# A change to a kernel

A Trainium2 kernel in raw Bass. Each change is traced through the code before it is run; then its result is given, and at the end why.

## The inputs

From the reference program:

~~~python
kernel_name = 'mk_gnn_preln_d2_gnn_r8_15b216'
~~~

The reference program's inputs, by name, type and shape:

~~~text
x: float32 [12500, 128]
src: int32 [400000]
dst: int32 [400000]
edge_attr_64: float32 [400000, 64]
edge_type_8: int32 [400000]
edge_weight1: float32 [400000, 1]
L0_gnn_We1: float32 [320, 32]
L0_gnn_be1: float32 [32]
L0_gnn_We2: float32 [32, 128]
L0_gnn_be2: float32 [128]
L0_gnn_Wn1: float32 [256, 64]
L0_gnn_bn1: float32 [64]
L0_gnn_Wn2: float32 [64, 128]
L0_gnn_bn2: float32 [128]
L1_gnn_W: float32 [8, 128, 128]
L1_gnn_b: float32 [8, 128]
~~~

## The kernel

This version passes the check below. Parts that the changes do not touch are left out, as marked.

~~~python
import concourse.bass as bass
from concourse import mybir
from contextlib import ExitStack
def gnn_two_layers(nc, x, src_t, dst_t, etype_t, weight_t, dst_c, edge_cols,
                   we1, be1, we2, be2, wn1, bn1, wn2, bn2, w_rel, b_rel, out):
    f32, bf16, i32, u32 = mybir.dt.float32, mybir.dt.bfloat16, mybir.dt.int32, mybir.dt.uint32
    ALU, ACT, AX = mybir.AluOpType, mybir.ActivationFunctionType, mybir.AxisListType
    ds = bass.ds
    P = 128
    NPAD, D = x.shape
    TPG = 7
    NG = NPAD // (P * TPG)
    NTILE = NG * TPG
    TC = 4
    CH = TC * P
    NCH = src_t.shape[1] // TC
    NROW = dst_c.shape[0]
    NPAIR = NCH // 2
    SL = 4
    W = 32
    EA = edge_cols.shape[1] // 2
    H1 = we2.shape[0]
    H2 = wn2.shape[0]
    QR = H1 + H2
    R = w_rel.shape[0]
    RANGE_AT = 4
    MAXPASS = (NPAD + W - 1) // W
    TOP = NPAD - W
    KEY = W + 2
    EPS = 1e-5
    SUP = 16
    NSUP = NCH // SUP
    FED_ROWS = P // SUP
    FED_AT = 13
    NQ = (NCH + SL - 1) // SL
    assert NG % 2 == 0 and NCH % 2 == 0 and NCH > 2 * SL and TC * H1 == P and 2 * H2 == P and 2 * EA == P and 3 * W <= P
    assert NQ % 2 == 0 and W == 32
    QP = max(q for q in range(1, P + 1) if NROW % q == 0)
    QC = NROW // QP
    p_tab = nc.dram_tensor("p_tab", [NPAD, H1], f32).ap()
    qr_tab = nc.dram_tensor("qr_tab", [NPAD, QR], f32).ap()
    h_tab = nc.dram_tensor("h_tab", [NPAD, D], f32).ap()
    base_d = nc.dram_tensor("base_d", [QP, QC], f32).ap()
    range_d = nc.dram_tensor("range_d", [QP, QC], f32).ap()
    ctx = ExitStack()
    with ctx:
        def sb(name, shape, dt=f32):
            return ctx.enter_context(nc.sbuf_tensor(name, shape, dt))
        def sem(name):
            return ctx.enter_context(nc.semaphore(name))
        def slot_sems(name, n=SL):
            return [sem(f"{name}{k}") for k in range(n)]
        w_node = sb("w_node", [P, P])
# ... lines 54 to 65 left out
        ident = sb("ident", [P, P])
# ... lines 67 to 82 left out
        base_i = sb("base_i", [P, NROW], i32)
# ... lines 84 to 91 left out
        PQ = 4
        assert QC * CH + NROW + 2 * TPG * P <= 2 * NCH * TC and 2 * TPG * P <= SL * TC * D
        pqr_late = late[:, QC * CH + NROW:QC * CH + NROW + 2 * TPG * P]
        HB = 4
# ... lines 96 to 104 left out
        def in_shared(n):
            nonlocal taken
            taken += n
            return shared[:, taken - n:taken]
        ea = [in_shared(TC * EA) for s in range(SL)]
        prow = [in_shared(TC * H1).rearrange("p (t o) -> p t o", o=H1) for s in range(SL)]
# ... lines 111 to 116 left out
        RW = R * W
        hot_rel = [shared[:, k * TC * RW:(k + 1) * TC * RW].rearrange("p (t n) -> p t n", n=RW) for k in range(2)]
        rel_sums = [h[k].rearrange("p j d -> p (j d)")[:, 0:2 * RW].rearrange("p (r c n) -> p r c n", r=R, c=2) for k in range(2)]
        et_w = [sb(f"et_w{s}", [P, TC, R]) for s in range(SL)]
        w_sums = [sb(f"w_sums{k}", [R, 2, W]) for k in range(2)]
        offset = [sb(f"offset{k}", [P, 2 * TC]) for k in range(2)]
        key = [sb(f"key{k}", [P, 2 * TC]) for k in range(2)]
        idx = [sb(f"idx{k}", [P, SL * TC], i32) for k in range(2)]
        qr_f = [sb(f"qr_f{s}", [3 * W, QR]) for s in range(SL)]
        qr_w = [sb(f"qr_w{s}", [3 * W, QR], bf16) for s in range(SL)]
        hot = [sb(f"hot{s}", [P, TC, W]) for s in range(SL)]
        hotT = [sb(f"hotT{s}", [3 * W, CH], bf16) for s in range(2)]
        h1_sb = sb("h1_sb", [P, P])
        h2_sb = sb("h2_sb", [P, 2 * P])
        tile_sums = sb("tile_sums", [P, D])
        fed_rows = h[2][:, 0:4, :].rearrange("p (k f) d -> p k f d", f=2)
        fed_ids = [h[3].rearrange("p j d -> p (j d)")[0:1, 2 * k * P:2 * (k + 1) * P].bitcast(i32) for k in range(2)]
        bank = [ctx.enter_context(nc.psum_tensor(f"bank{k}", [P, 512], f32)) for k in range(8)]
        ps_h1, ps_msg1, ps_h2, ps_msg2, ps_tiles, ps_agg = bank[0:6]
# ... lines 136 to 164 left out
        pass_step = sem("pass_step")
        idx_landed, ea_landed = slot_sems("idx_landed", 2), slot_sems("ea_landed")
        qr_landed, prow_landed = slot_sems("qr_landed"), slot_sems("prow_landed")
        dst_wide_landed = slot_sems("dst_wide_landed")
        h1_summed, h2_summed, hot_built = slot_sems("h1_summed"), slot_sems("h2_summed"), slot_sems("hot_built")
        split_hi, split_lo = slot_sems("split_hi"), slot_sems("split_lo")
        split_res, split_mid = sem("split_res"), sem("split_mid")
        msg1_summed, msg2_summed = sem("msg1_summed"), sem("msg2_summed")
        tiles_summed, chunk_summed = sem("tiles_summed"), sem("chunk_summed")
        h1_done, msg1_done, h2_done = sem("h1_done"), sem("msg1_done"), sem("h2_done")
        msg2_biased, msg2_done = sem("msg2_biased"), sem("msg2_done")
        tiles_copied, agg_added = sem("tiles_copied"), sem("agg_added")
        idx1_landed, rows_landed = slot_sems("idx1_landed", 2), slot_sems("rows_landed")
# ... lines 178 to 189 left out
        N_NODE_CONST = len(w_node_parts)
# ... lines 191 to 202 left out
        N_CONST = len(edge_consts)
        assert N_CONST <= 3 * (NG - 2)
        HALVES = ((0, 4), (4, TPG))
        SLOT_USES = [(NCH - s + SL - 1) // SL for s in range(SL)]
        HALF_USES = [(NPAIR + 1) // 2, NPAIR // 2]
        class Chunk:
            def __init__(self, m, quad, u):
                self.m, self.slot, q = m, u % SL, quad + u // SL
                self.quad = q
                self.i = q * SL + self.slot
                self.turn = m * SLOT_USES[self.slot] + q
                self.n = m * NCH + self.i
        class Pair:
            def __init__(self, m, quad, u):
                quad, self.half = quad + u // 2, u % 2
                self.chunks = [Chunk(m, quad, 2 * self.half + k) for k in range(2)]
                self.turn = m * HALF_USES[self.half] + quad
                self.other_turn = m * HALF_USES[1 - self.half] + quad + self.half
                self.n = m * NPAIR + 2 * quad + self.half
                self.m, self.quad = m, quad
                self.tiles = ds((quad * SL + 2 * self.half) * TC, 2 * TC)
        def paired(m_, eng, step):
            L = (NPAIR - 2) // 2
            at = lambda i, quad=0: Pair(m_, quad + i // 2, i % 2)
            step(at(0), None, at(1))
            with eng.Fori(0, L) as quad:
                for i in range(1, 3):
                    step(at(i, quad), at(i - 1, quad), at(i + 1, quad))
            for i in range(2 * L + 1, NPAIR):
                step(at(i), at(i - 1), at(i + 1) if i + 1 < NPAIR else None)
            step(None, at(NPAIR - 1), None)
        def group(t, g, n=1):
            return t[:, g * TPG:(g + n) * TPG, :]
        def banks_of(k, n):
            return bank[2 * (k % n)], bank[2 * (k % n) + 1]
        def tiles_of(ps, n):
            return ps[:, 0:n * P].rearrange("p (j d) -> p j d", d=P)
        def wait_if(eng, semaphore, count):
            if count > 0:
                eng.wait_ge(semaphore, count)
        def all_chunks(eng, m, step):
            with eng.Fori(0, NCH // SL) as quad:
                for u in range(SL):
                    step(Chunk(m, quad, u))
            for u in range(NCH % SL):
                step(Chunk(m, NCH // SL, u))
        def all_quads(eng, m, step):
            with eng.Fori(0, NQ // 2 - 1) as two:
                for k in range(2):
                    for u in range(SL):
                        step(Chunk(m, two * 2 + k, u), k, m * (NQ // 2) + two)
            for k in range(2):
                for u in range(min(SL, NCH - (NQ - 2 + k) * SL)):
                    step(Chunk(m, NQ - 2 + k, u), k, m * (NQ // 2) + (NQ // 2 - 1))
        assert NSUP % 2 == 0 and NCH == NSUP * SUP + FED_AT + 1 and 2 * SUP % (2 * SL) == 0
        LONE_USES = [NSUP // 2 + 1, NSUP // 2]
        class Lone:
            def __init__(self, m, two, half):
                self.m, self.half = m, half
                self.k = two * 2 + half
                self.turn = m * LONE_USES[half] + two
                self.ids_turn = m * (NSUP + 1) + self.k
        def superchunks(eng, m, step):
            with eng.Fori(0, NSUP // 2) as two:
                for half in range(2):
                    for u in range(SUP):
                        quad = (half * SUP + u) // SL
                        step(Chunk(m, two * (2 * SUP // SL) + quad, u % SL), u, quad % 2,
                             m * (NQ // 2) + two * (SUP // SL) + quad // 2, Lone(m, two, half), Lone(m, two + half, 1 - half))
            for u in range(NCH - NSUP * SUP):
                quad = NSUP * SUP // SL + u // SL
                step(Chunk(m, quad, u % SL), u, quad % 2, m * (NQ // 2) + quad // 2, Lone(m, NSUP // 2, 0), None)
        def tiles_gathered(c, u, lone):
            if c.slot != FED_AT % SL:
                return TC * c.turn + TC
            return (c.m * (TC * SLOT_USES[c.slot] - 2 * (NSUP + 1)) + lone.k * (TC * SUP // SL - 2)
                    + (TC * (u // SL + 1) - 2 * (u >= FED_AT)))
        def feed(eng, f, lone, piece, landed):
            _, at = nc.values_load_multi_w_load_instructions(
                fed_ids[lone.half][0:1, f * P + piece * FED_ROWS:f * P + (piece + 1) * FED_ROWS], engines=(eng.engine,),
                min_val=0, max_val=NPAD - 1, skip_runtime_bounds_check_because="a source node's number is below the number of nodes")
            for k, row in enumerate(at):
                p = piece * FED_ROWS + k
                eng.dma_start(fed_rows[p:p + 1, lone.half, f, :], h_tab[ds(row, 1), :]).then_inc(landed[lone.half], 16)
        def feed_step(eng, f, lead, u, lone, after, landed):
            first = FED_AT - lead - SUP + 1
            if u - first < SUP:
                feed(eng, f, lone, u - first, landed)
            elif after:
                if u == first + SUP:
                    eng.wait_ge(fed_ids_landed, 16 * after.ids_turn + 16)
                    hold(eng)
                feed(eng, f, after, u - first - SUP, landed)
        def feed_first(eng, f, lead, m, landed):
            eng.wait_ge(fed_ids_landed, 16 * Lone(m, 0, 0).ids_turn + 16)
            hold(eng)
            for piece in range(SUP - 1 - FED_AT + lead):
                feed(eng, f, Lone(m, 0, 0), piece, landed)
        def quads_after_first(eng, m, step):
            for k in range(2):
                for u in range(SL):
                    step(Chunk(m, k, u), k, k > 0)
            with eng.Fori(1, NQ // 2 - 1) as two:
                for k in range(2):
                    for u in range(SL):
                        step(Chunk(m, two * 2 + k, u), k, True)
            for k in range(2):
                for u in range(min(SL, NCH - (NQ - 2 + k) * SL)):
                    step(Chunk(m, NQ - 2 + k, u), k, True)
        def pipelined(m_, eng, step):
            L = (NCH - 3) // SL
            assert 2 + SL * L + 2 < NCH
            at = lambda i, quad=0: Chunk(m_, quad + i // SL, i % SL) if not isinstance(quad, int) or i < NCH else None
            step(at(0), None, None, at(1), at(2), at(3))
            step(at(1), at(0), None, at(2), at(3), at(4))
            with eng.Fori(0, L) as quad:
                for i in range(2, SL + 2):
                    step(*(at(k, quad) for k in (i, i - 1, i - 2, i + 1, i + 2, i + 3)))
            for i in range(2 + SL * L, NCH):
                step(*(at(k) for k in (i, i - 1, i - 2, i + 1, i + 2, i + 3)))
            step(None, at(NCH - 1), at(NCH - 2), None, None, None)
            step(None, None, at(NCH - 1), None, None, None)
        def all_free(eng, *semaphores):
            for semaphore in semaphores:
                eng.nop(nofuse=True).then_inc(semaphore, 1)
        def hold(eng):
            eng.nop(nofuse=True)
        def number_of_passes(eng):
            eng.wait_ge(passes_set, 1)
            return eng.value_load(passes_i[0:1, 0:1], min_val=1, max_val=MAXPASS)
        def window_start(eng, c):
            return eng.value_load(base_i[0:1, ds(c.i, 1)], min_val=0, max_val=TOP)
        def node_rows(t, group, n=1):
            return t[ds(group * (TPG * P), n * TPG * P), :].rearrange("(j p) d -> p j d", p=P)
        def wide(ap, n):
            p, a = ap.shape
            return ap.rearrange("p (a b) -> p a b", b=1).broadcast_to([p, a, n])
        def tiled(ap, n):
            p, a = ap.shape
            return ap.rearrange("p (b a) -> p b a", b=1).broadcast_to([p, n, a])
        @block.sync
        def _(sp):
            def load_x(g):
                sp.dma_start(group(res, g), node_rows(x, g)).then_inc(x_landed[g], 16)
            def load_idx(quad, k, landed):
                if isinstance(quad, int) and quad == NQ - 1:
                    n = NCH * TC - quad * SL * TC
                else:
                    n = SL * TC
                sp.dma_start(idx[k][:, 0:n], src_t[:, ds(quad * (SL * TC), n)]).then_inc(landed[k], 16)
            for g in range(2):
                load_x(g)
            for there, source in w_node_parts:
                sp.dma_start(there, source).then_inc(node_consts_landed, 16)
            for g in range(2, 5):
                load_x(g)
            sp.dma_start(dst_rows[:, :, :], dst_c.rearrange("(q k) e -> q k e", q=QP)).then_inc(dst_landed, 16)
            for g in range(5, NG):
                load_x(g)
            load_idx(0, 0, idx_landed)
            load_idx(1, 1, idx_landed)
            sp.dma_start(dst_f[:, :].bitcast(i32), dst_t).then_inc(dstf_landed, 16)
            sp.wait_ge(zeroed, 5)
            for g in range(NG):
                sp.wait_ge(pqr_copied, 2 * g + 2)
                sp.dma_start(node_rows(p_tab, g), pqr[g % PQ][:, :, 0:H1]).then_inc(p_stored[g % PQ], 16)
                sp.dma_start(node_rows(qr_tab, g), pqr[g % PQ][:, :, H1:P]).then_inc(p_stored[g % PQ], 16)
                if g == RANGE_AT - 2:
                    sp.wait_ge(range_set, 3)
# ... lines 372 to 377 left out
                for there, source in edge_consts[3 * g:3 * g + 3]:
                    sp.dma_start(there, source).then_inc(consts_landed, 16)
            passes = number_of_passes(sp)
            def tables_stored(eng):
                for k in range(PQ):
                    eng.wait_ge(p_stored[k], 32 * ((NG - k + PQ - 1) // PQ))
            def layer0_pass(m):
                sp.wait_ge(pass_ready, m + 1)
                hold(sp)
                def step(c, k, later):
                    s = c.slot
                    sp.wait_ge(h1_summed[s], c.turn + 1)
                    hold(sp)
                    sp.dma_start(ea[s][:, :], edge_cols[ds(c.i, 1), :, :].rearrange("c p n -> (c p) n")).then_inc(ea_landed[s], 16)
                    sp.wait_ge(hot_built[s], c.turn + 1)
                    hold(sp)
                    sp.dma_start(dst_wide[s], dst_c[ds(c.i, 1), :].rearrange("c e -> (c e)").partition_broadcast(3 * W))\
                      .then_inc(dst_wide_landed[s], 16)
                    if s == SL - 1 and later:
                        load_idx(c.quad + 1, 1 - k, idx_landed)
                    start = window_start(sp, c)
                    sp.wait_ge(split_hi[s], c.turn + 1)
                    hold(sp)
                    sp.dma_start(qr_f[s][:, :], qr_tab[ds(start, W), :].rearrange("(a w) o -> a w o", a=1).broadcast_to([3, W, QR]))\
                      .then_inc(qr_landed[s], 16)
                quads_after_first(sp, m, step)
                for s in range(SL):
                    sp.wait_ge(h1_summed[s], m * SLOT_USES[s] + SLOT_USES[s] + 1)
                    hold(sp)
                load_idx(0, 0, idx_landed)
                load_idx(1, 1, idx_landed)
            tables_stored(sp)
            with sp.Fori(0, passes) as m:
                layer0_pass(m)
            for k in range(2):
                sp.wait_ge(idx_landed[k], passes * (16 * NQ // 2) + 16)
                hold(sp)
            load_idx(0, 0, idx1_landed)
            sp.dma_start(et_key.bitcast(i32), etype_t).then_inc(ids_landed, 16)
            sp.dma_start(w_f, weight_t).then_inc(weight_landed, 16)
            for g in range(NG):
                sp.wait_ge(h_done, NG + g + 1)
                sp.dma_start(node_rows(h_tab, g), h[g % HB]).then_inc(h_stored[g % HB], 16)
            passes = number_of_passes(sp)
            passes = number_of_passes(sp)
            def load_ids(lone):
                sp.dma_start(fed_ids[lone.half], src_t[:, ds((lone.k * SUP + FED_AT) * TC, 2)].rearrange("p o -> o p"),
                             allow_slow_non_contiguous=True).then_inc(fed_ids_landed, 16)
            def layer1_pass(m):
                def step(c, u, k, two, lone, after):
                    if c.slot == 1 and not (after is None and u > NCH - NSUP * SUP - SL):
                        sp.wait_ge(rows_landed[0], 16 * TC * c.turn + 16 * TC)
                        hold(sp)
                        load_idx(c.quad + 1, 1 - k, idx1_landed)
                    if u == 5 and after:
                        load_ids(after)
                    feed_step(sp, 0, 0, u, lone, after, sp_row_landed)
# ... lines 435 to 453 left out
        def _(pool):
# ... lines 455 to 461 left out
            for k in range(3):
                pool.wait_ge(ramps_set, k + 2)
                pool.iota(row_i[k * W:(k + 1) * W, :], [[0, 1]], base=0, channel_multiplier=1).then_inc(ramps_set, 1)
            pool.wait_ge(ramps_set, 5)
            pool.memset(ident[:, :], 0.0).then_inc(ident_set, 1)
            pool.wait_ge(ident_set, 1)
            pool.affine_select(out=ident[:, :], in_=ident[:, :], compare_op=ALU.not_equal, fill=1.0, base=0,
                               pattern=[[-1, P]], channel_multiplier=1).then_inc(ident_set, 1)
            def gather(c, k, two, table, rows_of, used, idx_there, landed, tiles=range(TC)):
                s = c.slot
                pool.wait_ge(used[s], c.turn + 1)
                hold(pool)
                pool.wait_ge(idx_there[k], 16 * two + 16)
                hold(pool)
                for t in tiles:
                    pool.indirect_dma_start(
                        out=rows_of[s][:, t, :], out_offset=None, in_=table,
                        in_offset=bass.IndirectOffsetOnAxis(ap=idx[k][:, s * TC + t:s * TC + t + 1], axis=0),
                    ).then_inc(landed[s], 16)
            passes = number_of_passes(pool)
            for k in range(PQ):
                pool.wait_ge(p_stored[k], 32 * ((NG - k + PQ - 1) // PQ))
            with pool.Fori(0, passes) as m:
                all_quads(pool, m, lambda c, k, two: gather(c, k, two, p_tab, prow, h1_summed, idx_landed, prow_landed))
            for g in range(NG):
                pool.wait_ge(agg_transposed, 2 * g + 2)
                pool.memset(agg[:, g * TPG * P:(g + 1) * TPG * P], 0.0).then_inc(agg_cleared, 1)
            for k in range(HB):
                pool.wait_ge(h_stored[k], 16 * ((NG - k + HB - 1) // HB))
            passes = number_of_passes(pool)
            def step1(c, u, k, two, lone, after):
                gather(c, k, two, h_tab, rows, scattered, idx1_landed, rows_landed, range(2 if u == FED_AT else 0, TC))
            with pool.Fori(0, passes) as m:
                superchunks(pool, m, step1)
        @block.scalar
        def _(act):
            all_free(act, *sums_copied, *split_hi)
            def std_of(n, g):
                act.wait_ge(aggr_done, n + 1)
                act.activation(std[:, g * TPG:(g + 1) * TPG], mv[:, g * TPG:(g + 1) * TPG, 1], ACT.Sqrt, bias=eps_col[:, 0:1])\
                   .then_inc(std_done, 1)
            def normalise(n, g):
                act.wait_ge(shift_done, n + 1)
                for j in range(TPG):
                    at = g * TPG + j
                    ins = act.activation(h[g % HB][:, j, :], res[:, at, :], ACT.Relu, bias=shift[:, at:at + 1],
                                         scale=rstd[:, at:at + 1])
                ins.then_inc(h_done, 1)
            def copy_hT(g):
                for a, (t0, t1) in enumerate(HALVES):
                    act.wait_ge(h_transposed, 2 * g + a + 1)
                    act.activation(agg[:, (g * TPG + t0) * P:(g * TPG + t1) * P], banks_of(2 * g, 4)[a][:, 0:(t1 - t0) * P], ACT.Copy)\
                       .then_inc(hT_copied, 1)
# ... lines 515 to 529 left out
            def split_first(c):
                s = c.slot
                act.wait_ge(qr_landed[s], 16 * c.turn + 16)
                act.activation(ps_split[s], qr_f[s][0:2 * W, :], ACT.Copy)
                act.activation(qr_w[s][:, :], qr_f[s][:, :], ACT.Copy).then_inc(split_hi[s], 1)
            def split_second(c):
                act.wait_ge(split_res, c.n + 1)
                act.activation(qr_w[c.slot][0:2 * W, :], ps_split[c.slot], ACT.Copy).then_inc(split_mid, 1)
            def relu_h2(c):
                act.wait_ge(h2_summed[c.slot], c.turn + 2)
                act.activation(h2_sb[:, :], ps_h2[:, 0:2 * P], ACT.Relu, bias=bn1_col[:, 0:1]).then_inc(h2_done, 1)
            def copy_tile_sums(c):
                act.wait_ge(tiles_summed, c.n + 1)
                act.activation(tile_sums[:, :], ps_tiles[:, 0:D], ACT.Copy).then_inc(tiles_copied, 1)
            def relu_msg1(c):
                act.wait_ge(msg1_summed, c.n + 1)
                act.activation(msg1_sb[:, :], ps_msg1[:, :], ACT.Relu, bias=be2_col[:, 0:1]).then_inc(msg1_done, 1)
            def relu_msg2(c):
                act.wait_ge(msg2_biased, c.n + 1)
                act.activation(msg2_sb[:, :], msg2_sb[:, :], ACT.Relu).then_inc(msg2_done, 1)
            act.wait_ge(consts_landed, 16 * N_CONST)
            passes = number_of_passes(act)
            def step(c, before, before2, after, after2, after3):
                if before:
                    relu_h2(before)
                if before2:
                    copy_tile_sums(before2)
                if c:
                    relu_msg1(c)
                if before:
                    relu_msg2(before)
                if after2:
                    split_second(after2)
                if after3:
                    split_first(after3)
# ... lines 565 to 570 left out
            act.wait_ge(ids_landed, 16)
            act.activation(et_key, et_key.bitcast(i32), ACT.Copy, scale=float(KEY), bias=1.0).then_inc(edges_set, 1)
            def copy_mid(g):
                t0, t1 = HALVES[1]
                act.wait_ge(agg_transposed, 2 * g + 2)
                act.activation(group(res, g)[:, t0:t1, :], tiles_of(banks_of(g, 3)[1], t1 - t0), ACT.Copy).then_inc(mid_copied, 1)
# ... lines 577 to 586 left out
            def copy_sums(c, u, k, two, lone, after):
                half, k = c.slot // 2, c.slot % 2
                if k == 0:
                    act.wait_ge(projected[half], c.m * HALF_USES[half] + c.quad + 1)
                act.wait_ge(scattered[c.slot], c.turn + 2)
                act.activation(rel_sums[half][:, :, k, :], bank[c.slot][:, 0:RW].rearrange("p (r n) -> p r n", n=W), ACT.Copy)
                act.activation(w_sums[half][:, k, :], bank[c.slot][0:R, RW:RW + W], ACT.Copy).then_inc(sums_copied[c.slot], 1)
                feed_step(act, 1, 2, u, lone, after, act_row_landed)
# ... lines 595 to 600 left out
        def _(dve):
            all_free(dve, agg_added, *hot_built, *pair_added)
            def statistics(n, g):
                for j in range(TPG):
                    ins = dve.bn_stats(stats[:, g % 2, j, :], res[:, g * TPG + j, :])
                ins.then_inc(stats_done, 1)
                dve.wait_ge(stats_done, n + 1)
                for j in range(TPG):
                    ins = dve.bn_aggr(mv[:, g * TPG + j, :], stats[:, g % 2, j, :])
                ins.then_inc(aggr_done, 1)
            def scales(n, g):
                there = slice(g * TPG, (g + 1) * TPG)
                dve.wait_ge(std_done, n + 1)
                dve.reciprocal(rstd[:, there], std[:, there]).then_inc(rstd_done, 1)
                dve.wait_ge(rstd_done, n + 1)
                dve.scalar_tensor_tensor(out=shift[:, there], in0=mv[:, there, 0], scalar=-1.0, in1=rstd[:, there],
                                         op0=ALU.mult, op1=ALU.mult).then_inc(shift_done, 1)
            def copy_pqr(g):
                if g >= PQ:
                    dve.wait_ge(p_stored[g % PQ], 32 * (g // PQ))
                for a, (t0, t1) in enumerate(HALVES):
                    dve.wait_ge(pqr_ready, 2 * g + a + 1)
                    dve.tensor_copy(pqr[g % PQ][:, t0:t1, :], tiles_of(banks_of(2 * g + 1, 4)[a], t1 - t0)).then_inc(pqr_copied, 1)
            def least_and_range():
                dve.wait_ge(dst_landed, 16)
                dve.tensor_reduce(least[:, :], dst_rows[:, :, :].bitcast(u32), AX.X, ALU.min).then_inc(range_set, 1)
                dve.tensor_reduce(most[:, :], dst_rows[:, :, :], AX.X, ALU.max).then_inc(range_set, 1)
                dve.wait_ge(range_set, 2)
                dve.tensor_tensor(most[:, :], most[:, :], least[:, :], ALU.subtract).then_inc(range_set, 1)
            def ramps():
                dve.wait_ge(ramps_set, 5)
                dve.tensor_copy(iota_key[:, :, :], iota_key_i[:, :, :])
                dve.tensor_copy(iota_f[:, :], iota_i[:, :])
                dve.tensor_copy(row_f[:, :], row_i[:, :]).then_inc(prep_step, 1)
                dve.wait_ge(ident_set, 2)
                dve.tensor_tensor(fold_tiles[:, :], ident[:, 0:W], ident[:, W:2 * W], ALU.add).then_inc(fold_step, 1)
                for t in range(2, TC):
                    dve.wait_ge(fold_step, t - 1)
                    dve.tensor_tensor(fold_tiles[:, :], fold_tiles[:, :], ident[:, t * W:(t + 1) * W], ALU.add).then_inc(fold_step, 1)
            def first_windows():
                dve.tensor_scalar_min(base_c[:, :], base0[:, :], float(TOP)).then_inc(pass_step, 1)
                dve.wait_ge(pass_step, 1)
                dve.tensor_copy(base_i[:, :], base_c[:, :]).then_inc(pass_ready, 1)
            def count_passes():
                dve.wait_ge(range_back, 32)
                dve.tensor_reduce(range_max[:, :], range_row[:, :], AX.X, ALU.max).then_inc(range_step, 1)
                dve.wait_ge(range_step, 1)
                dve.tensor_copy(range_i[:, 0:1], range_max[:, :]).then_inc(range_step, 1)
                dve.wait_ge(range_step, 2)
                dve.tensor_single_scalar(range_i[:, 1:2], range_i[:, 0:1], 5, ALU.logical_shift_right).then_inc(range_step, 1)
                dve.wait_ge(range_step, 3)
                dve.tensor_scalar_add(passes_i[:, :], range_i[:, 1:2], 1).then_inc(passes_set, 1)
# ... lines 653 to 667 left out
            def set_windows(m, step, ready, steps):
                dve.tensor_scalar_add(base_f[:, :], base_f[:, :], float(W)).then_inc(step, 1)
                dve.wait_ge(step, steps + 1)
                dve.tensor_scalar_min(base_c[:, :], base_f[:, :], float(TOP)).then_inc(step, 1)
                dve.wait_ge(step, steps + 2)
                dve.tensor_copy(base_i[:, :], base_c[:, :]).then_inc(ready, 1)
            def match_window(c):
                return dve.scalar_tensor_tensor(
                    out=hot[c.slot][:, :, :], in0=tiled(ps_iota, TC), scalar=base_c[:, ds(c.i, 1)],
                    in1=wide(dst_f[:, ds(c.i * TC, TC)], W), op0=ALU.add, op1=ALU.is_equal)
# ... lines 678 to 687 left out
            def build_hot(c):
                s = c.slot
                match_window(c)
                dve.wait_ge(dst_wide_landed[s], 16 * c.turn + 16)
                hold(dve)
                dve.scalar_tensor_tensor(out=hotT[s % 2][:, :], in0=dst_wide[s], scalar=base_c[0:3 * W, ds(c.i, 1)],
                                         in1=ps_row.broadcast_to([3 * W, CH]), op0=ALU.subtract, op1=ALU.is_equal)\
                   .then_inc(hot_built[s], 1)
            def remainder(c, before=None):
                s = c.slot
                dve.wait_ge(split_hi[s], c.turn + 2)
                if before:
                    last_part(before)
                dve.tensor_tensor(ps_split[s], ps_split[s], qr_w[s][0:2 * W, :], ALU.subtract).then_inc(split_res, 1)
            def last_part(c):
                s = c.slot
                dve.wait_ge(split_mid, c.n + 1)
                dve.tensor_tensor(qr_w[s][0:W, :], ps_split[s][0:W, :], qr_w[s][0:W, :], ALU.subtract).then_inc(split_lo[s], 1)
            def relu_h1(c):
                dve.wait_ge(h1_summed[c.slot], c.turn + 2)
                dve.tensor_scalar(h1_sb[:, :], ps_h1[:, 0:P], be1_col[:, 0:1], 0.0, ALU.add, ALU.max).then_inc(h1_done, 1)
            def add_chunk(c):
                start = window_start(dve, c)
                dve.wait_ge(chunk_summed, c.n + 1)
                dve.wait_ge(agg_added, c.n + 1)
                dve.tensor_tensor(agg[:, ds(start, W)], agg[:, ds(start, W)], ps_agg[:, 0:W], ALU.add).then_inc(agg_added, 1)
            def bias_msg2(c):
                dve.wait_ge(msg2_summed, c.n + 1)
                dve.tensor_tensor(msg2_sb[:, :], ps_msg2[:, :], bn2_rep[:, :], ALU.add).then_inc(msg2_biased, 1)
            def step(c, before, before2, after, after2, after3):
                if c:
                    relu_h1(c)
                if after2:
                    remainder(after2, after)
                elif after:
                    last_part(after)
                if after:
                    build_hot(after)
                if before2:
                    add_chunk(before2)
                if before:
                    bias_msg2(before)
# ... lines 730 to 737 left out
            def add_mid(g):
                t0, t1 = HALVES[0]
                there = group(res, g)[:, t0:t1, :]
                dve.wait_ge(agg_transposed, 2 * g + 1)
                dve.tensor_tensor(there, there, tiles_of(banks_of(g, 3)[0], t1 - t0), ALU.add).then_inc(mid_added, 1)
# ... lines 743 to 785 left out
            def add_pair(p):
                for n, c in enumerate(p.chunks):
                    start = window_start(dve, c)
                    dve.wait_ge(projected[p.half], p.turn + 2)
                    if n == 0:
                        dve.wait_ge(pair_added[p.half], p.turn + 1)
                        dve.wait_ge(pair_added[1 - p.half], p.other_turn + 1)
                    else:
                        dve.wait_ge(half_added, p.n + 1)
                    dve.tensor_tensor(agg[:, ds(start, W)], agg[:, ds(start, W)], bank[4 + p.half][:, n * W:(n + 1) * W],
                                      ALU.add).then_inc(pair_added[p.half] if n else half_added, 1)
            def step1(pair, before, after):
                if after:
                    build_hot1(after)
                if before:
                    add_pair(before)
# ... lines 802 to 814 left out
        def _(pe):
            all_free(pe, *h1_summed, *h2_summed, *scattered, *projected)
            pe.wait_ge(ident_set, 2)
            def transpose_h(g):
                pe.wait_ge(h_done, g + 1)
                wait_if(pe, hT_copied, 2 * (g - 1))
                for a, (t0, t1) in enumerate(HALVES):
                    for j in range(t0, t1):
                        ins = pe.transpose(banks_of(2 * g, 4)[a][:, (j - t0) * P:(j - t0 + 1) * P], h[g % HB][:, j, :], ident[:, :])
                    ins.then_inc(h_transposed, 1)
            def project_nodes(g):
                wait_if(pe, pqr_copied, 2 * (g - 1))
                for a, (t0, t1) in enumerate(HALVES):
                    pe.wait_ge(hT_copied, 2 * g + a + 1)
                    for j in range(t0, t1):
                        ins = pe.matmul(banks_of(2 * g + 1, 4)[a][:, (j - t0) * P:(j - t0 + 1) * P],
                                        agg[:, (g * TPG + j) * P:(g * TPG + j + 1) * P], w_node[:, :], start=True, stop=True)
                    ins.then_inc(pqr_ready, 1)
            pe.wait_ge(node_consts_landed, 16 * N_NODE_CONST)
            for g in range(NG + 1):
                if g < NG:
                    transpose_h(g)
                if g >= 1:
                    project_nodes(g - 1)
            pe.wait_ge(pqr_copied, 2 * NG)
            pe.wait_ge(consts_landed, 16 * N_CONST)
            pe.wait_ge(fold_step, TC - 1)
            def sum_h1(c):
                s = c.slot
                pe.wait_ge(ea_landed[s], 16 * c.turn + 16)
                for q in range(2):
                    pe.matmul(ps_h1[:, 0:P], w1_pair[:, q, :], ea[s][:, q * P:(q + 1) * P], start=(q == 0), stop=False)
                pe.wait_ge(split_lo[s], c.turn + 1)
                pe.wait_ge(hot_built[s], c.turn + 2)
                for t in range(TC):
                    pe.matmul(ps_h1[t * H1:(t + 1) * H1, 0:P], qr_w[s][:, 0:H1], hotT[s % 2][:, t * P:(t + 1) * P],
                              start=False, stop=False)
                pe.wait_ge(prow_landed[s], 16 * TC * c.turn + 16 * TC)
                pe.matmul(ps_h1[:, 0:P], prow[s][:, :, :].rearrange("p t o -> p (t o)"), ident[:, :], start=False, stop=True)\
                  .then_inc(h1_summed[s], 1)
            def sum_msg1(c):
                pe.wait_ge(h1_done, c.n + 1)
                for t in range(TC):
                    ins = pe.matmul(ps_msg1[:, t * P:(t + 1) * P], w2_tile[:, t, :], h1_sb[:, :], start=True, stop=True)
                ins.then_inc(msg1_summed, 1)
            def sum_h2(c):
                s = c.slot
                pe.wait_ge(msg1_done, c.n + 1)
                for a in range(2):
                    there = ps_h2[a * H2:(a + 1) * H2, 0:2 * P]
                    cols = slice(a * 2 * P, (a + 1) * 2 * P)
                    pe.matmul(there, wn1_msg[:, :], msg1_sb[:, cols], start=True, stop=False)
                    ins = pe.matmul(there, qr_w[s][:, H1:QR], hotT[s % 2][:, cols], start=False, stop=True)
                ins.then_inc(h2_summed[s], 1)
            def sum_msg2(c):
                pe.wait_ge(h2_done, c.n + 1)
                for t in range(TC):
                    a, b = t // 2, t % 2
                    ins = pe.matmul(ps_msg2[:, t * P:(t + 1) * P], h2_sb[:, b * P:(b + 1) * P], wn2_half[:, a, :],
                                    start=True, stop=True)
                ins.then_inc(msg2_summed, 1)
            def sum_tiles(c):
                pe.wait_ge(msg2_done, c.n + 1)
                for t in range(TC):
                    ins = pe.matmul(ps_tiles[t * W:(t + 1) * W, 0:D], hot[c.slot][:, t, :], msg2_sb[:, t * P:(t + 1) * P],
                                    start=True, stop=True)
                ins.then_inc(tiles_summed, 1)
            def sum_chunk(c):
                pe.wait_ge(tiles_copied, c.n + 1)
                pe.wait_ge(agg_added, c.n + 1)
                pe.matmul(ps_agg[:, 0:W], tile_sums[:, :], fold_tiles[:, :], start=True, stop=True).then_inc(chunk_summed, 1)
            passes = number_of_passes(pe)
            def step(c, before, before2, after, after2, after3):
                if before:
                    sum_h2(before)
                if c:
                    sum_h1(c)
                if before2:
                    sum_tiles(before2)
                if c:
                    sum_msg1(c)
                if before2:
                    sum_chunk(before2)
                if before:
                    sum_msg2(before)
            with pe.Fori(0, passes) as m:
                pipelined(m, pe, step)
            pe.wait_ge(agg_added, passes * NCH + 1)
            for g in range(NG):
                (t0, t1), (t2, t3) = HALVES
# ... lines 905 to 907 left out
                for j in range(t0, t1):
                    at = (g * TPG + j) * P
                    ins = pe.transpose(first[:, (j - t0) * P:(j - t0 + 1) * P], agg[:, at:at + P], ident[:, :])
                ins.then_inc(agg_transposed, 1)
                pe.matmul(second[:, 0:(t3 - t2) * P], ident[:, :], group(res, g)[:, t2:t3, :].rearrange("p j d -> p (j d)"),
                          start=True, stop=False)
# ... lines 914 to 933 left out
            def project(p):
                for c in p.chunks:
                    pe.wait_ge(sums_copied[c.slot], c.turn + 2)
                pe.wait_ge(pair_added[p.half], p.turn + 1)
                there = bank[4 + p.half][:, 0:2 * W]
                for r in range(R):
                    pe.matmul(there, w_rel_sb[:, r, :], rel_sums[p.half][:, r, :, :].rearrange("p c n -> p (c n)"),
                              start=(r == 0), stop=False)
                pe.matmul(there, b_rel_sb[:, :], w_sums[p.half][:, :, :].rearrange("p c n -> p (c n)"), start=False, stop=True)\
                  .then_inc(projected[p.half], 1)
            def step1(pair, before, u, lone):
                if pair:
                    for k, c in enumerate(pair.chunks):
                        scatter(c, u + k, lone)
                if before:
                    project(before)
            PAIRS = SUP // 2
# ... lines 951 to 970 left out
def kernel(x, src, dst, edge_attr_64, edge_type_8, edge_weight1, L0_gnn_We1, L0_gnn_be1, L0_gnn_We2, L0_gnn_be2,
# ... lines 972 to 976 left out
    nodes, width = x.shape
    edges = src.shape[0]
    group, chunk, tiles, block = 2 * 7 * 128, 512, 4, 2 * 512
# ... lines 980 to 982 left out
    def padded(a, n, value=0):
        a = np.asarray(a)
        return np.concatenate([a, np.full((n,) + a.shape[1:], value, a.dtype)])
    def by_partition(a):
        return np.ascontiguousarray(a.reshape(n_chunks, chunk // tiles, tiles).transpose(1, 0, 2).reshape(chunk // tiles, -1))
    def tile_major(a):
        return a.reshape(n_chunks, chunk // tiles, tiles).transpose(0, 2, 1).reshape(n_chunks, chunk)
    def edge_columns(a):
        a = a.reshape(n_chunks, chunk // tiles, 2, 2, a.shape[1])
        return a.transpose(0, 3, 4, 2, 1).reshape(n_chunks, 2 * a.shape[-1], 2 * chunk // tiles)
# ... lines 993 to 1007 left out
    args = [nc.dram_tensor(k, a.shape, mybir.dt.from_np(a.dtype), kind="ExternalInput").ap() for k, a in arrays.items()]
    args.append(nc.dram_tensor("out_x", [nodes + n_pad, width], mybir.dt.float32, kind="ExternalOutput").ap())
# ... lines 1010 to 1013 left out
~~~

## The check

Each version is built for the chip and then run in the instruction-level simulator with its race detector on. The run must end, and the outputs must be finite and agree with the reference within bounds. A version can fail by a data race, a semaphore race, a deadlock, NaN or inf, wrong values, a read of memory that it has not written, or a refusal by the build. The simulator fills memory that was never written with NaN and refuses most reads of bytes that still belong to an earlier tile.

## Change 1, to the kernel above

~~~diff
--- before.py
+++ after.py
@@ -32,6 +32,10 @@
     NSUP = NCH // SUP
     FED_ROWS = P // SUP
     FED_AT = 13
+    LONG = 32
+    NLONG = (NCH - 2) // LONG
+    FED_P = 1
+    PIECE = 4
     NQ = (NCH + SL - 1) // SL
     assert NG % 2 == 0 and NCH % 2 == 0 and NCH > 2 * SL and TC * H1 == P and 2 * H2 == P and 2 * EA == P and 3 * W <= P
     assert NQ % 2 == 0 and W == 32
@@ -123,6 +127,8 @@
         key = [sb(f"key{k}", [P, 2 * TC]) for k in range(2)]
         idx = [sb(f"idx{k}", [P, SL * TC], i32) for k in range(2)]
         qr_f = [sb(f"qr_f{s}", [3 * W, QR]) for s in range(SL)]
+        fed_p = sb("fed_p", [P, FED_P, H1])
+        fed_p_ids = [sb(f"fed_p_ids{f}", [1, P], i32) for f in range(FED_P)]
         qr_w = [sb(f"qr_w{s}", [3 * W, QR], bf16) for s in range(SL)]
         hot = [sb(f"hot{s}", [P, TC, W]) for s in range(SL)]
         hotT = [sb(f"hotT{s}", [3 * W, CH], bf16) for s in range(2)]
@@ -168,6 +174,7 @@
         dst_wide_landed = slot_sems("dst_wide_landed")
         h1_summed, h2_summed, hot_built = slot_sems("h1_summed"), slot_sems("h2_summed"), slot_sems("hot_built")
         split_hi, split_lo = slot_sems("split_hi"), slot_sems("split_lo")
+        fed_p_ids_landed, fed_p_landed = slot_sems("fed_p_ids_landed", FED_P), slot_sems("fed_p_landed", FED_P)
         split_res, split_mid = sem("split_res"), sem("split_mid")
         msg1_summed, msg2_summed = sem("msg1_summed"), sem("msg2_summed")
         tiles_summed, chunk_summed = sem("tiles_summed"), sem("chunk_summed")
@@ -298,30 +305,57 @@
             hold(eng)
             for piece in range(SUP - 1 - FED_AT + lead):
                 feed(eng, f, Lone(m, 0, 0), piece, landed)
-        def quads_after_first(eng, m, step):
-            for k in range(2):
-                for u in range(SL):
-                    step(Chunk(m, k, u), k, k > 0)
-            with eng.Fori(1, NQ // 2 - 1) as two:
-                for k in range(2):
-                    for u in range(SL):
-                        step(Chunk(m, two * 2 + k, u), k, True)
-            for k in range(2):
-                for u in range(min(SL, NCH - (NQ - 2 + k) * SL)):
-                    step(Chunk(m, NQ - 2 + k, u), k, True)
+        assert LONG % (2 * SL) == 0
+        class Long:
+            def __init__(self, m, long, i, tail=False):
+                self.i, self.long, self.turn = i, long, m * NLONG + long
+                self.feeds = 2 <= i and not tail
+                self.fed = self.feeds and i == LONG + 1
+                less = FED_P if i % SL == 1 else 0
+                fed_chunks = NLONG if tail else int(i >= LONG + 1)
+                self.tiles = (m * (TC * SLOT_USES[i % SL] - less * NLONG) + long * (TC * LONG // SL - less)
+                              + (TC * (i // SL + 1) - less * fed_chunks))
+        def chunk_of(m, at):
+            return Chunk(m, at.long * (LONG // SL) + at.i // SL, at.i % SL)
+        def longs(eng, m, step):
+            for i in range(2):
+                step(Long(m, 0, i))
+            with eng.Fori(0, NLONG) as long:
+                for i in range(2, LONG + 2):
+                    step(Long(m, long, i))
+            for i in range(2 + LONG * NLONG, NCH):
+                step(Long(m, 0, i, tail=True))
         def pipelined(m_, eng, step):
-            L = (NCH - 3) // SL
-            assert 2 + SL * L + 2 < NCH
-            at = lambda i, quad=0: Chunk(m_, quad + i // SL, i % SL) if not isinstance(quad, int) or i < NCH else None
-            step(at(0), None, None, at(1), at(2), at(3))
-            step(at(1), at(0), None, at(2), at(3), at(4))
-            with eng.Fori(0, L) as quad:
-                for i in range(2, SL + 2):
-                    step(*(at(k, quad) for k in (i, i - 1, i - 2, i + 1, i + 2, i + 3)))
-            for i in range(2 + SL * L, NCH):
-                step(*(at(k) for k in (i, i - 1, i - 2, i + 1, i + 2, i + 3)))
-            step(None, at(NCH - 1), at(NCH - 2), None, None, None)
-            step(None, None, at(NCH - 1), None, None, None)
+            at = lambda i, long=0: Chunk(m_, long * (LONG // SL) + i // SL, i % SL) if not isinstance(long, int) or i < NCH else None
+            def run(i, place, long=0):
+                step(*(at(k, long) for k in (i, i - 1, i - 2, i + 1, i + 2, i + 3)), place)
+            first = lambda i: Long(m_, 0, i)
+            step(at(0), None, None, at(1), at(2), at(3), first(0))
+            step(at(1), at(0), None, at(2), at(3), at(4), first(1))
+            with eng.Fori(0, NLONG) as long:
+                for i in range(2, LONG + 2):
+                    run(i, Long(m_, long, i), long)
+            for i in range(2 + LONG * NLONG, NCH):
+                run(i, Long(m_, 0, i, tail=True))
+            step(None, at(NCH - 1), at(NCH - 2), None, None, None, None)
+            step(None, None, at(NCH - 1), None, None, None, None)
+        def pieces_fed_at(at, first, last):
+            extra = [first + 7 * (k + 1) for k in range(P // PIECE - (last + 1 - first))]
+            if not at.feeds or not first <= at.i <= last:
+                return range(0)
+            n = at.i - first + sum(e < at.i for e in extra)
+            return range(n, n + 1 + (at.i in extra))
+        def load_p_ids(eng, f, at):
+            eng.dma_start(fed_p_ids[f][0:1, :], src_t[:, ds((at.long * LONG + LONG + 1) * TC + f, 1)].rearrange("p o -> o p"),
+                          allow_slow_non_contiguous=True).then_inc(fed_p_ids_landed[f], 16)
+        def p_row_numbers(eng, f, piece):
+            return nc.values_load_multi_w_load_instructions(
+                fed_p_ids[f][0:1, piece * PIECE:(piece + 1) * PIECE], engines=(eng.engine,), min_val=0, max_val=NPAD - 1,
+                skip_runtime_bounds_check_because="a source node's number is below the number of nodes")[1]
+        def feed_p(eng, f, piece, numbers):
+            for k, row in enumerate(numbers):
+                p = piece * PIECE + k
+                eng.dma_start(fed_p[p:p + 1, f, :], p_tab[ds(row, 1), :]).then_inc(fed_p_landed[f], 16)
         def all_free(eng, *semaphores):
             for semaphore in semaphores:
                 eng.nop(nofuse=True).then_inc(semaphore, 1)
@@ -360,7 +394,6 @@
             for g in range(5, NG):
                 load_x(g)
             load_idx(0, 0, idx_landed)
-            load_idx(1, 1, idx_landed)
             sp.dma_start(dst_f[:, :].bitcast(i32), dst_t).then_inc(dstf_landed, 16)
             sp.wait_ge(zeroed, 5)
             for g in range(NG):
@@ -384,7 +417,13 @@
             def layer0_pass(m):
                 sp.wait_ge(pass_ready, m + 1)
                 hold(sp)
-                def step(c, k, later):
+                starts = []
+                def load_starts(quad, first):
+                    _, starts[first:] = nc.values_load_multi_w_load_instructions(
+                        base_i[0:1, ds(quad * SL + first, SL - first)], engines=(sp.engine,), min_val=0, max_val=TOP,
+                        skip_runtime_bounds_check_because="VectorE clips a window's first node to 0 and TOP")
+                def step(at):
+                    c = chunk_of(m, at)
                     s = c.slot
                     sp.wait_ge(h1_summed[s], c.turn + 1)
                     hold(sp)
@@ -393,25 +432,33 @@
                     hold(sp)
                     sp.dma_start(dst_wide[s], dst_c[ds(c.i, 1), :].rearrange("c e -> (c e)").partition_broadcast(3 * W))\
                       .then_inc(dst_wide_landed[s], 16)
-                    if s == SL - 1 and later:
-                        load_idx(c.quad + 1, 1 - k, idx_landed)
-                    start = window_start(sp, c)
+                    if at.i == 2 or s == 0:
+                        load_starts(c.quad, s)
+                    if s == 2 and at.i // SL + 1 < NQ:
+                        sp.wait_ge(prow_landed[0], 16 * TC * c.turn + 16 * TC)
+                        hold(sp)
+                        load_idx(c.quad + 1, 1 - at.i // SL % 2, idx_landed)
                     sp.wait_ge(split_hi[s], c.turn + 1)
                     hold(sp)
-                    sp.dma_start(qr_f[s][:, :], qr_tab[ds(start, W), :].rearrange("(a w) o -> a w o", a=1).broadcast_to([3, W, QR]))\
+                    sp.dma_start(qr_f[s][:, :], qr_tab[ds(starts[s], W), :].rearrange("(a w) o -> a w o", a=1).broadcast_to([3, W, QR]))\
                       .then_inc(qr_landed[s], 16)
-                quads_after_first(sp, m, step)
+                    if at.feeds and at.i == 2:
+                        load_p_ids(sp, 0, at)
+                    if at.feeds and at.i == SL + 1:
+                        sp.wait_ge(fed_p_ids_landed[0], 16 * at.turn + 16)
+                        hold(sp)
+                    for piece in pieces_fed_at(at, SL + 1, LONG + 1):
+                        feed_p(sp, 0, piece, p_row_numbers(sp, 0, piece))
+                longs(sp, m, step)
                 for s in range(SL):
                     sp.wait_ge(h1_summed[s], m * SLOT_USES[s] + SLOT_USES[s] + 1)
                     hold(sp)
                 load_idx(0, 0, idx_landed)
-                load_idx(1, 1, idx_landed)
             tables_stored(sp)
             with sp.Fori(0, passes) as m:
                 layer0_pass(m)
-            for k in range(2):
-                sp.wait_ge(idx_landed[k], passes * (16 * NQ // 2) + 16)
-                hold(sp)
+            sp.wait_ge(idx_landed[0], passes * (16 * NQ // 2) + 16)
+            hold(sp)
             load_idx(0, 0, idx1_landed)
             sp.dma_start(et_key.bitcast(i32), etype_t).then_inc(ids_landed, 16)
             sp.dma_start(w_f, weight_t).then_inc(weight_landed, 16)
@@ -482,7 +529,11 @@
             for k in range(PQ):
                 pool.wait_ge(p_stored[k], 32 * ((NG - k + PQ - 1) // PQ))
             with pool.Fori(0, passes) as m:
-                all_quads(pool, m, lambda c, k, two: gather(c, k, two, p_tab, prow, h1_summed, idx_landed, prow_landed))
+                def step0(at):
+                    two = m * (NQ // 2) + at.long * (LONG // (2 * SL)) + at.i // (2 * SL)
+                    gather(chunk_of(m, at), at.i // SL % 2, two, p_tab, prow, h1_summed, idx_landed, prow_landed,
+                           range(FED_P if at.fed else 0, TC))
+                longs(pool, m, step0)
             for g in range(NG):
                 pool.wait_ge(agg_transposed, 2 * g + 2)
                 pool.memset(agg[:, g * TPG * P:(g + 1) * TPG * P], 0.0).then_inc(agg_cleared, 1)
@@ -549,7 +600,7 @@
                 act.activation(msg2_sb[:, :], msg2_sb[:, :], ACT.Relu).then_inc(msg2_done, 1)
             act.wait_ge(consts_landed, 16 * N_CONST)
             passes = number_of_passes(act)
-            def step(c, before, before2, after, after2, after3):
+            def step(c, before, before2, after, after2, after3, at):
                 if before:
                     relu_h2(before)
                 if before2:
@@ -714,7 +765,7 @@
             def bias_msg2(c):
                 dve.wait_ge(msg2_summed, c.n + 1)
                 dve.tensor_tensor(msg2_sb[:, :], ps_msg2[:, :], bn2_rep[:, :], ALU.add).then_inc(msg2_biased, 1)
-            def step(c, before, before2, after, after2, after3):
+            def step(c, before, before2, after, after2, after3, at):
                 if c:
                     relu_h1(c)
                 if after2:
@@ -839,7 +890,7 @@
             pe.wait_ge(pqr_copied, 2 * NG)
             pe.wait_ge(consts_landed, 16 * N_CONST)
             pe.wait_ge(fold_step, TC - 1)
-            def sum_h1(c):
+            def sum_h1(c, at):
                 s = c.slot
                 pe.wait_ge(ea_landed[s], 16 * c.turn + 16)
                 for q in range(2):
@@ -849,9 +900,16 @@
                 for t in range(TC):
                     pe.matmul(ps_h1[t * H1:(t + 1) * H1, 0:P], qr_w[s][:, 0:H1], hotT[s % 2][:, t * P:(t + 1) * P],
                               start=False, stop=False)
-                pe.wait_ge(prow_landed[s], 16 * TC * c.turn + 16 * TC)
-                pe.matmul(ps_h1[:, 0:P], prow[s][:, :, :].rearrange("p t o -> p (t o)"), ident[:, :], start=False, stop=True)\
-                  .then_inc(h1_summed[s], 1)
+                pe.wait_ge(prow_landed[s], 16 * at.tiles)
+                if at.fed:
+                    for f in range(FED_P):
+                        pe.wait_ge(fed_p_landed[f], 16 * P * at.turn + 16 * P)
+                        pe.matmul(ps_h1[f * H1:(f + 1) * H1, 0:P], fed_p[:, f, :], ident[:, :], start=False, stop=True)
+                    for t in range(FED_P, TC):
+                        ins = pe.matmul(ps_h1[t * H1:(t + 1) * H1, 0:P], prow[s][:, t, :], ident[:, :], start=False, stop=True)
+                else:
+                    ins = pe.matmul(ps_h1[:, 0:P], prow[s][:, :, :].rearrange("p t o -> p (t o)"), ident[:, :], start=False, stop=True)
+                ins.then_inc(h1_summed[s], 1)
             def sum_msg1(c):
                 pe.wait_ge(h1_done, c.n + 1)
                 for t in range(TC):
@@ -884,11 +942,11 @@
                 pe.wait_ge(agg_added, c.n + 1)
                 pe.matmul(ps_agg[:, 0:W], tile_sums[:, :], fold_tiles[:, :], start=True, stop=True).then_inc(chunk_summed, 1)
             passes = number_of_passes(pe)
-            def step(c, before, before2, after, after2, after3):
+            def step(c, before, before2, after, after2, after3, at):
                 if before:
                     sum_h2(before)
                 if c:
-                    sum_h1(c)
+                    sum_h1(c, at)
                 if before2:
                     sum_tiles(before2)
                 if c:
~~~

### Trace

**1. The diff in order.**
- Constants LONG=32, NLONG, FED_P=1, PIECE=4.
- Buffers `fed_p` [128,1,32] f32 and `fed_p_ids0` [1,128] i32, plus two semaphores.
- `quads_after_first` is replaced by `Long`, `longs` and a rewritten `pipelined`, with new helpers `pieces_fed_at`, `load_p_ids`, `p_row_numbers`, `feed_p`.
- SP: `load_idx(1, 1)` is removed at the start and at each pass end. Window starts are loaded four at a time. The idx load moves to slot 2 behind `prow_landed[0]`. The feeding is added, and the post-loop wait keeps idx_landed[0] only.
- Pool: `gather` runs over `longs` and skips tile 0 of a fed chunk.
- ACT and DVE: `step` gains `at`.
- PE: `sum_h1` waits on `at.tiles` and splits the last matmul on ps_h1 for a fed chunk.

**2. Loop coverage.** `NCH == NSUP * SUP + FED_AT + 1` with NSUP even gives NCH = 32a+14. Then NLONG = (32a+12)//32 = a and NQ = 8a+4. `longs` visits 0 and 1, then 32·long+2..32·long+33, then 32a+2..32a+13, so each chunk occurs once. `pipelined` looks ahead to i+3 = 36 in its last trip, chunk 32a+4 < 32a+14, so no absent chunk is referenced inside the loop. Every call of `step` in `pipelined` passes seven arguments.

**3. Gather counts.** The fed chunk is i=33, slot 1, and the pool issues `range(1, 4)` there.
- long=0, i=33: PE waits for 4·9−1 = 35 tiles; issued 8·4+3 = 35.
- long=1, i=5 (chunk 37): 31+8 = 39; issued ten uses, 40−1 = 39.
- Tail, i=32a+13: 4(8a+4)−a, equal to what is issued.
- Other slots have less=0 and keep 4 per use.

All agree. The next use of a slot starts only after `h1_summed[s]`, so no later increment can fill an earlier wait.

**4. idx counts.** Quad 0 comes from the prologue or the pass end. Quad q+1 is loaded at slot 2 of quad q into `idx[1 - at.i // SL % 2]`. The last slot-2 chunk is in quad 8a+2 and loads quad 8a+3 = NQ−1. In the tail `at.long` is 0, so the quad is a Python int and `load_idx` takes the short length 8. Pool waits 16·two+16 with two = 4·long + i//8 = q//2. Each buffer gets NQ/2 loads per pass, and idx[0] one extra, which the final wait `passes * (16 * NQ // 2) + 16` covers. The dropped wait on idx[1] is harmless, since pool waited for its last load and SP then waited for all `h1_summed`.

**5. Does the moved idx load overwrite indices still in use?** Quad q+1 lands where quad q−1 was. The old place, slot 3, had `h1_summed[3]` of quad q−1 behind it. The new wait is `sp.wait_ge(prow_landed[0], 16 * TC * c.turn + 16 * TC)`. In pass 0, c.turn = q, so the slot 0 gathers of quad q must have landed. Pool issues them after every gather of quad q−1. The Trainium skill's DMA page says that for a DMA issued from GpSimd the Q7 cores generate the descriptors, so the indices of the earlier gathers have been consumed by then. Slots 0–2 of quad q−1 are also covered by `h1_summed`. Pass 0 is ordered.

**6. And in pass 1?** c is a slot 2 chunk, and `SLOT_USES` is 8a+4 for slots 0 and 1 but 8a+3 for slots 2 and 3. In pass m, c.turn = m(8a+3)+q, which is m short of slot 0's count. With m=1 the wait is met when slot 0 of quad q−1 has landed. `h1_summed[2]` still brings quad q−1 up to slot 2, but nothing visible on SP orders slot 3's gather of quad q−1 before the overwrite. This is a real weakness, reachable only with passes ≥ 2. `passes_i` is (largest destination range of a row of 512 edges >> 5) + 1. The preparation of the inputs is left out, so the number is not shown. The window W=32 is built so that a row normally fits one window, and each further pass would repeat every chunk of layer 0, so one pass is the likely case.

**7. Can the new SP wait deadlock?** At chunk i (slot 2) SP wants the gather of chunk i−2. That needs its idx (loaded one quad earlier) and `h1_summed[0]` for chunk i−6, for which SP already waited at chunk i−2. Pool's preceding gathers need sums of chunks i−7 and earlier. PE can finish these with loads SP issued already. No cycle.

**8. Feeding counts.** `pieces_fed_at(at, 5, 33)`: 29 steps and 32 pieces give extras at 12, 19, 26. i=5 gives piece 0; i=12 gives 7 and 8; i=33 gives 28+3 = 31. So 32 pieces of 4 rows, 128 DMAs, 2048 increments. PE waits 2048·turn+2048 with turn = m·NLONG+long. Chunk 33's own SP step issues the last piece and needs only chunk 29's sums, so PE's wait is satisfiable.

**9. Is single-buffered `fed_p` overwritten too early?** Its next write is at i=5 of the next long, chunk 32(long+1)+5. SP first waits `h1_summed[1]` ≥ turn+1, meaning the preceding slot 1 chunk, 32(long+1)+1, is summed. That is exactly the fed chunk that read `fed_p`, and `hold(sp)` follows. The write is ordered.

`fed_p_ids` is rewritten at i=2 by SP after SP itself loaded all 32 pieces into registers and issued DMAs using them; it is read only after `16 * at.turn + 16` with one DMA in flight. The column is (32·long+33)·4+0, tile 0 of the fed chunk, and each p fetches the matching p_tab row, so the ids are the right ones.

**10. Window starts.** i=0 loads four; i=2 reloads slots 2 and 3; every slot 0 loads four. The first tail chunk, 32a+2, satisfies neither `at.i == 2` nor `s == 0`. Is `starts[2]` stale? The Python list holds values loaded at i=32 of the loop, quad 8·long+8. On the last trip that is quad 8a, the tail's quad, and slot 3 likewise. It stays right provided the registers survive the loop exit, where nothing reassigns them.

The last load, quad 8a+3, reads columns 32a+12..32a+15 of `base_i` [P, NROW]. If NROW were NCH this would run two past. NROW comes from `dst_c`, whose padding is left out. The assert `QC * CH + NROW + 2 * TPG * P <= 2 * NCH * TC` needs about NCH ≥ 600 and a smooth NROW. For NCH=782, 782 itself has QP=46, QC=17 and fails (8704 > 6256), while 784 (112·7) passes with 6160. That suggests NROW is padded, without proving it.

**11. PE legality.** `ps_h1[f * H1:(f + 1) * H1, 0:P]` is one quadrant; lhsT `fed_p[:, f, :]` is [128,32] fp32 against `ident`. Output row o of block t is column o of tile t, as in the whole matmul. The q=0 matmul set start over all four quadrants, so the four start=False matmuls accumulate. The increment sits on the last, and the Trainium skill's TensorE page states that matmuls complete in program order. prow tile 0 of the fed chunk is stale but unread.

**12. Space.** 128+512 bytes per partition and two semaphores are added; the growth is small and the total cannot be formed.

**13. Weighing.** The counts, the feed and the PE split hold. The riskiest new access, the write of `fed_p` for the next long, is closed by `sp.wait_ge(h1_summed[s], c.turn + 1)`. What remains is the slot 0 versus slot 2 turn mismatch, a data race only if the inputs need a second pass, and the width of `base_i`. A pass is forecast, with a data race as the main alternative.

Verdict before the run: it passes the check (chance of passing: 77 in 100).

### Result

The version passed the check. It also gave the right result on a Trainium2 chip.

## Why change 1 passed

A near version deadlocked:

~~~text
DeadlockException: Deadlock detected!
simulate(): machine quiescent with 29 timeline(s) still parked — deadlock:
  Core 0: PE waits for PL, PL waits for SP, SP waits for PE.
  The program has branches, so an instruction said to be still to come may never run.
  Core 0: PE is stuck at I-17890 (Matmult, kernel.py:911)
~~~

From that version to this one:

~~~diff
--- before.py
+++ after.py
@@ -435,5 +435,5 @@
                     if at.i == 2 or s == 0:
                         load_starts(c.quad, s)
-                    if s == 2 and at.i < NCH - SL:
+                    if s == 2 and at.i // SL + 1 < NQ:
                         sp.wait_ge(prow_landed[0], 16 * TC * c.turn + 16 * TC)
                         hold(sp)
~~~

The change could most easily have broken at the last index load of a pass. With NCH = 32a+14, NQ = 8a+4. The last slot-2 chunk is at.i = 32a+10, in quad 8a+2, and only its step can load quad 8a+3 into `idx[1]`. The line `if s == 2 and at.i // SL + 1 < NQ:` gives 8a+3 < 8a+4, true, so the load is issued.

The near version tested `at.i < NCH - SL`, that is 32a+10 < 32a+10, false. The load is skipped and `idx_landed[1]` ends pass 0 at 16(4a+1). Pool, at chunk 32a+12, needs 16·(4a+1)+16 = 16(4a+2).

The message closes the cycle "PE waits for PL, PL waits for SP, SP waits for PE". It names a Matmult but no semaphores. Likely they are `prow_landed[0]` on PE, `idx_landed[1]` on Pool, and on SP the pass-end `h1_summed[s]` wait, where slot 0 lacks chunk 32a+12.

The deciding rule comes from the code: each quad Pool gathers needs exactly one load, since the waits count 16 per load. The removed `load_idx(1, 1, idx_landed)` only ever brought quad 1. Quad 8a+3 came from the slot 3 step before the change and comes from the slot 2 step now, so a skipped load has no other source.

The trace in hindsight. Step 4 decided it: it put the last slot-2 chunk in quad 8a+2 and counted NQ/2 loads per buffer. Step 7 closed the new `prow_landed` wait. 

Step 5 infers that earlier indices were consumed; the DMA page gives Q7 descriptor generation, not when indices are read. Step 6's "one pass is the likely case" is a guess, the inputs' preparation being left out; its turn mismatch (8a+4 uses against 8a+3) is in the passing version, and a second pass is not shown to have run. Step 10's NROW padding was unproven.

The pass settles for this input that the window reads stayed in bounds and that the `starts` values held in the tail. It does not settle multi-pass ordering.

To carry over. When a prefetch moves to another step of an unrolled loop and its guard is rewritten, evaluate the guard at the last step that must issue the load, and compare the loads per buffer with the consumer's last wait.
